# A change to a kernel

A Trainium2 kernel in raw Bass. Each change is traced through the code before it is run; then its result is given, and at the end why.

## The inputs

The reference program's inputs, by name, type and shape:

~~~text
x: float32 [3125, 128]
src: int32 [100000]
dst: int32 [100000]
L0_gnn_W1: float32 [128, 256]
L0_gnn_b1: float32 [256]
L0_gnn_W2: float32 [256, 128]
L0_gnn_b2: float32 [128]
L1_gnn_W1: float32 [128, 16]
L1_gnn_b1: float32 [16]
L1_gnn_W2: float32 [16, 128]
L1_gnn_b2: float32 [128]
L2_gnn_W: float32 [128, 128]
L2_gnn_att_src: float32 [4, 32]
L2_gnn_att_dst: float32 [4, 32]
L2_gnn_bias: float32 [128]
L2_gnn_W_res: float32 [128, 128]
L2_gnn_bn_gamma: float32 [128]
L2_gnn_bn_beta: float32 [128]
L2_gnn_bn_mean: float32 [128]
L2_gnn_bn_var: float32 [128]
L3_gnn_Wn: float32 [128, 128]
L3_gnn_bn: float32 [128]
L3_gnn_WQ: float32 [4, 128, 128]
L3_gnn_bQ: float32 [4, 128]
L3_gnn_WK: float32 [4, 128, 128]
L3_gnn_bK: float32 [4, 128]
L3_gnn_WV: float32 [4, 128, 128]
L3_gnn_bV: float32 [4, 128]
L3_gnn_WO: float32 [4, 128, 128]
L3_gnn_bO: float32 [4, 128]
L3_gnn_ln_g: float32 [4, 128]
L3_gnn_ln_b: float32 [4, 128]
L3_gnn_Wout: float32 [128, 128]
L3_gnn_bout: float32 [128]
~~~

## The kernel

This version passes the check below. Parts that the changes do not touch are left out, as marked.

~~~python
from contextlib import ExitStack
import numpy as np
import concourse.bass as bass
from concourse import mybir
FP32, BF16, FP16, I32 = mybir.dt.float32, mybir.dt.bfloat16, mybir.dt.float16, mybir.dt.int32
FP32R = mybir.dt.float32r
ALU = mybir.AluOpType
ACT = mybir.ActivationFunctionType
AX = mybir.AxisListType
N, E, D = 3125, 100000, 128
T = 125
NT = N // T
# ... lines 13 to 23 left out
W = 16
# ... lines 25 to 32 left out
        self.sem, self.n = sem, 0
# ... lines 34 to 40 left out
LANDED = 32
def load_rows(eng, out, in_, landed):
    eng.dma_start(out[0:WIDE], in_[0:WIDE]).then_inc(landed, 16)
    eng.dma_start(out[WIDE:T], in_[WIDE:T]).then_inc(landed, 16)
# ... lines 45 to 49 left out
class Norm:
    def __init__(self, sem, name, stat, x, h, spare, relu=True):
# ... lines 52 to 55 left out
    def scalar(self, act):
# ... lines 57 to 60 left out
        for t in range(self.by_act):
            last = act.activation(self.h[:, t, :], self.x[:, t, :], ACT.Relu if self.relu else ACT.Identity,
                                  bias=shift[:, t:t + 1], scale=root[:, t:t + 1])
# ... lines 64 to 66 left out
    def vector(self, dve, m, have_statistics=False):
# ... lines 68 to 83 left out
        dve.sem_inc(self.scales_ready, 1)
# ... lines 85 to 91 left out
def prepare(nc, G):
    with ExitStack() as ctx:
        sb = lambda name, shape, dt=FP32: ctx.enter_context(nc.sbuf_tensor(name, shape, dt))
        ps = lambda name, shape, dt=FP32: ctx.enter_context(nc.psum_tensor(name, shape, dt))
        sem = lambda name: ctx.enter_context(nc.semaphore(name))
# ... lines 97 to 127 left out
        turned = sem("turned")
        x, h, ident = G["x"], G["h"], G["ident"]
        norm = Norm(sem, "norm0", stat, x, h, work)
        with nc.Block() as block:
            @block.sync
            def _(sp):
# ... lines 134 to 146 left out
                load_rows(sp, x[:, :, :], G["x_in"].rearrange("(t p) d -> p t d", p=T), x_in)
# ... lines 148 to 158 left out
            def _(pool):
# ... lines 160 to 172 left out
                pool.memset(G["tiny"][:, :], TINY).then_inc(consts_ready, 1)
# ... lines 174 to 178 left out
            def _(dve):
# ... lines 180 to 196 left out
                for j in range(2):
                    for k, (bank, out) in enumerate(((key_ps, G["key"]), (sp_ps, G["place"]))):
                        dve.wait_ge(turned, 2 * j + k + 1)
# ... lines 200 to 224 left out
                dve.wait_ge(x_in, LANDED)
                norm.vector(dve, m)
            @block.tensor
            def _(pe):
                pe.wait_ge(consts_ready, 2)
                pe.wait_ge(keys_ready, 1)
                for j in range(2):
                    for bank, src in ((key_ps, d_f), (sp_ps, s_f)):
                        for i in range(PT):
                            at = j * PAIR + i * EP
                            last = pe.transpose(bank[:, j, i * ROWS:(i + 1) * ROWS], src[:, at:at + EP],
                                                ident[0:ROWS, 0:ROWS])
                        last.then_inc(turned, 1)
def build_counts(nc, G):
    BANKS = 3
    last_in_bank = [c - BANKS if c >= BANKS else max(k for k in range(NC) if k % BANKS == c) - NC for c in range(NC)]
    with ExitStack() as ctx:
        sb = lambda name, shape, dt=FP32: ctx.enter_context(nc.sbuf_tensor(name, shape, dt))
# ... lines 243 to 249 stand in the diff
        staged = sb("staged", [T, 2, WN])
        posf = sb("posf", [1, 2 * NPAIR])
        posi = sb("posi", [1, 2 * NPAIR], I32)
        shift = sb("shift", [EP, 1])
        dtile = sb("dtile", [T, T])
        deg_parts = [sb(f"deg_parts{p}", [T, NC]) for p in range(2)]
        h_tile = [sb(f"h_tile{p}", [T, D]) for p in range(2)]
        win = [ps(f"win{k}", [T, WN]) for k in range(2)]
        turn = [ps(f"turn{k}", [T, C4]) for k in range(BANKS)]
        acc = [ps(f"acc{k}", [D, C4]) for k in range(BANKS)]
        ranges, h, sums, ident, passed = G["ranges"], G["h"], G["agg"], G["ident"], G["passed"]
        hot_ready = sem("hot_ready")
        group_done = sem("group_done")
        win_copied = sem("win_copied")
        added = sem("added")
        pos_made = sem("pos_made")
        shift_made = sem("shift_made")
        zeroed = sem("zeroed")
        blk_full = sem("blk_full")
        blk_used = sem("blk_used")
        counts_out = [sem(f"counts_out{p}") for p in range(2)]
        turn_ready = sem("turn_ready")
        crow_made = sem("crow_made")
        bank_read = sem("bank_read")
        bias_made = sem("bias_made")
        bias_out = [sem(f"bias_out{p}") for p in range(2)]
        part_filled = sem("part_filled")
        part_added = sem("part_added")
        h_staged = sem("h_staged")
# ... lines 279 to 284 stand in the diff
            rounds = eng.value_load(ranges[0:1, 2:3], min_val=1, max_val=(N + W - 1) // W + 1)
            return turns, rounds
        def over_pairs(eng, b, turns, rounds, body, each_round=None, after_round=None):
            lo = eng.value_load(ranges[0:1, bass.ds(3 * b, 1)], min_val=0, max_val=NPAIR - 2)
            hi = eng.value_load(ranges[0:1, bass.ds(3 * b + 1, 1)], min_val=2, max_val=NPAIR)
            with eng.Fori(0, rounds) as _:
                if each_round:
                    each_round()
                with eng.Fori(lo, hi) as pair:
                    it = eng.snap(turns, min_val=0, max_val=2 ** 24)
                    body(pair, it)
                    eng.reg_add(turns, turns, 1)
                if after_round:
                    after_round()
        with nc.Block() as block:
            @block.sync
# ... lines 301 to 317 stand in the diff
                past = dve.alloc_register("rounds_past")
                dve.reg_mov(past, 0)
                dve.sem_inc(part_added, NC)
                dve.sem_inc(bias_made, NC)
                dve.sem_inc(shift_made, 1)
                dve.sem_inc(deg_done, 2)
                dve.sem_inc(diag_read, 1)
                lo, first, hi = (dve.alloc_register(f"pair_{k}") for k in ("lo", "first", "hi"))
                pair_no = lambda r, most: dve.snap(r, min_val=0, max_val=most)
                def made(b):
                    dve.wait_ge(shift_made, dve.snap(past, min_val=0, max_val=2 ** 24) + (b + 1))
                    dve.sem_inc(passed, 1)
                def body(pair, it):
                    for k in range(2):
                        dve.wait_ge(group_done, 2 * it + (k + 1))
                        for i in range(GT * k, GT * k + GT):
                            at = bass.ds(pair * PT + i, 1)
                            dve.tensor_scalar(hot_key[:, i, :], G["iota_win"][:, :], G["key"][:, at], shift[:, 0:1],
                                              ALU.subtract, ALU.is_equal)
# ... lines 337 to 340 left out
                def first_pair(b):
                    dve.reg_load(lo, ranges[0:1, bass.ds(3 * b, 1)])
                    dve.reg_load(hi, ranges[0:1, bass.ds(3 * b + 1, 1)])
                    made(b)
                    dve.memset(shift[:, :], 0.0).then_inc(shift_made, 1)
                    made(b + 1)
                    body(pair_no(lo, NPAIR - 2), dve.snap(turns, min_val=0, max_val=2 ** 24))
                    dve.reg_add(first, lo, 1)
                first_pair(0)
                def step(b, p, i2, final=False):
                    with dve.Fori(0, rounds) as _:
                        with dve.Fori(pair_no(first, NPAIR - 1), pair_no(hi, NPAIR)) as pair:
                            body(pair, dve.snap(turns, min_val=0, max_val=2 ** 24))
                        dve.wait_ge(hot_ready, 2 * dve.snap(turns, min_val=0, max_val=2 ** 24))
                        dve.tensor_scalar(shift[:, :], shift[:, :], float(WN), None, ALU.subtract).then_inc(shift_made, 1)
                        dve.reg_add(past, past, 1)
                        dve.reg_mov(first, lo)
                        made(b + 1)
                    if not final:
# ... lines 360 to 366 stand in the diff
                        dve.wait_ge(part_added, b * NC + (c + 1))
                        dve.tensor_tensor(sums[:, a:z], sums[:, a:z], acc[c % BANKS][:, 0:z - a], ALU.add).then_inc(part_added, 1)
                    dve.tensor_reduce(G["deg"][:, bass.ds(b, 1)], deg_parts[p][:, :], AX.X, ALU.add).then_inc(deg_done, 1)
                    dve.wait_ge(diag_ready, b + 1)
                    dve.tensor_reduce(G["selfc"][:, bass.ds(b, 1)], dtile[:, :], AX.X, ALU.add).then_inc(diag_read, 1)
                with dve.Fori(0, NT // 2) as i:
                    step(2 * i, 0, i)
                    step(2 * i + 1, 1, i)
                step(NT - 1, 0, NT // 2, final=True)
            @block.tensor
            def _(pe):
                turns, rounds = start(pe)
                pe.sem_inc(group_done, 2)
                pe.sem_inc(blk_used, 1)
                pe.sem_inc(part_filled, NC)
                def step(b, p, i2):
                    def body(pair, it):
                        for k in range(2):
                            pe.wait_ge(win_copied, 2 * it + (k + 1))
# ... lines 386 to 393 left out
                    def turn_chunk(c):
                        a, z = CHUNKS[c]
                        pe.wait_ge(bank_read, b * NC + (last_in_bank[c] + 1 + NC))
# ... lines 397 to 400 left out
                        a, z = CHUNKS[c]
                        pe.wait_ge(crow_made, b * NC + (c + 1))
                        pe.wait_ge(part_added, b * NC + (last_in_bank[c] + 1 + NC))
                        pe.matmul(acc[c % BANKS][:, 0:z - a], h_tile[p][:, :], crow[:, a:z],
                                  start=True, stop=True).then_inc(part_filled, 1)
                    turn_chunk(0)
                    for c in range(1, NC):
                        turn_chunk(c)
                        if c > 1:
                            sum_chunk(c - 2)
                    pe.wait_ge(turn_ready, b * NC + NC)
                    pe.sem_inc(blk_used, 1)
                    sum_chunk(NC - 2)
                    sum_chunk(NC - 1)
                pairs_of_blocks(pe, step)
            @block.scalar
            def _(act):
                turns, rounds = start(act)
# ... lines 419 to 424 stand in the diff
                            act.wait_ge(added, 2 * it + (k + 1))
# ... lines 426 to 439 stand in the diff
                turns, rounds = start(pool)
                past = pool.alloc_register("rounds_past")
# ... lines 442 to 447 stand in the diff
                def stage(b, p):
                    pool.tensor_copy(h_tile[p][:, :].unsqueeze(1), h[:, bass.ds(b, 1), :]).then_inc(h_staged, 1)
                stage(0, 0)
                pool.tensor_copy(posf[:, :], base[0:1, :]).then_inc(pos_made, 1)
                def step(b, p, i2, last=False):
                    def made(k):
                        pool.wait_ge(pos_made, 2 * pool.snap(past, min_val=0, max_val=2 ** 24) + (2 * b + k))
                        pool.sem_inc(passed, 1)
                    def each_round():
                        made(1)
                        pool.tensor_scalar(posi[:, :], posf[:, :], 0.0, float(W + T), ALU.max, ALU.min).then_inc(pos_made, 1)
                        pool.tensor_scalar(posf[:, :], posf[:, :], float(W), None, ALU.add).then_inc(pos_made, 1)
                        made(3)
                        pool.wait_ge(zeroed, b + 1)
                        pool.sem_inc(passed, 1)
                    def body(pair, it):
                        pos = [pool.value_load(posi[0:1, bass.ds(pair * 2 + k, 1)], min_val=0, max_val=W + T)
                               for k in range(2)]
                        for k in range(2):
                            pool.wait_ge(win_copied, 2 * it + (k + 3))
                            pool.wait_ge(added, 2 * it + (k + 2))
                            here = blk[p][:, :, bass.ds(pos[k], W)]
                            pool.tensor_tensor(here, here, staged[:, k, :].rearrange("s (t w) -> s t w", w=W), ALU.add).then_inc(added, 1)
# ... lines 471 to 475 left out
                    pool.sem_inc(blk_full, 1)
# ... lines 477 to 485 left out
                    pool.sem_inc(passed, 1)
                    stage(b + 1, 1 - p)
                    if p == 0:
                        pool.wait_ge(counts_out[1], LANDED * i2 + LANDED)
                    else:
                        pool.wait_ge(counts_out[0], LANDED * i2 + 2 * LANDED)
                    pool.wait_ge(blk_used, b + 1)
                    pool.sem_inc(passed, 1)
# ... lines 494 to 507 left out
        before = q - len(self.tiles)
# ... lines 509 to 517 left out
        at = self.first[name]
# ... lines 519 to 549 left out
def act_columns(act, banks, name, out, rows=128, func=None, bias=None, scale=1.0):
    for c, (a, z) in enumerate(CHUNKS):
        bank = banks.full(act, name, c)
        if bias is None:
            last = act.activation(out[:, a:z], bank[0:rows, 0:z - a], func or ACT.Copy, scale=scale)
        else:
            last = act.activation(out[:, a:z], bank[0:rows, 0:z - a], func or ACT.Identity, bias=bias, scale=scale)
# ... lines 557 to 560 left out
def layers_0_1(nc, G):
    HID = 16
    with ExitStack() as ctx:
        sb = lambda name, shape, dt=FP32: ctx.enter_context(nc.sbuf_tensor(name, shape, dt))
        ps = lambda name, shape, dt=FP32: ctx.enter_context(nc.psum_tensor(name, shape, dt))
        sem = lambda name: ctx.enter_context(nc.semaphore(name))
        x, h, agg, ident = G["x"], G["h"], G["agg"], G["ident"]
        cols = sb("cols0", [128, N])
        hid = [sb(f"hid{j}", [128, N]) for j in range(2)]
# ... lines 570 to 582 left out
        vcols = sb("vcols", [HID, N])
        counts = [sb(f"counts{p}", [T, N]) for p in range(2)]
# ... lines 585 to 601 left out
        with ExitStack() as mlp:
# ... lines 603 to 606 left out
            with nc.Block() as block:
# ... lines 608 to 637 left out
                def _(act):
# ... lines 639 to 641 left out
                    for j in range(2):
                        act_columns(act, banks, f"hid{j}", hid[j], func=ACT.Relu, bias=b1[:, j:j + 1])
# ... lines 644 to 646 left out
                def _(dve):
# ... lines 648 to 660 left out
                    for c in range(NC):
                        ts = tiles_of(c)
                        bank = banks.full(dve, "mlp", c)
                        here = x[:, ts[0]:ts[-1] + 1, :]
                        dve.tensor_tensor(here, here, rows_view(bank, c, D), ALU.add).then_inc(banks.read["dve"], 1)
                    banks.done(dve, "mlp")
                    norms[0].vector(dve, m)
                    dve.sem_inc(h_ready, 1)
# ... lines 669 to 671 left out
        with ExitStack() as convs:
            sum_ps = [convs.enter_context(nc.psum_tensor(f"conv_sum{c}", [HID, C4], FP32)) for c in range(NC)]
            rows_ps = convs.enter_context(nc.psum_tensor("conv_rows", [T, NT * HID], FP32))
            dve_done = sem("conv_dve_done")
            with nc.Block() as block:
                @block.sync
                def _(sp):
                    def load(t, p):
                        load_rows(sp, counts[p][:, :], G["counts_dram"][t, :, :], counts_in[p])
# ... lines 681 to 692 left out
                def _(pool):
                    for r in range(2):
                        if r:
                            pool.wait_ge(u_ready, r)
                        def stage(t, p, guard=True):
                            if guard:
                                pool.wait_ge(tile_used, NT * r + t - 1)
                                pool.sem_inc(G["passed"], 1)
# ... lines 701 to 708 left out
                def _(pe):
                    for r in range(2):
                        def tile(t, p, half, first=False, last=False):
                            pe.wait_ge(counts_in[p], LANDED * half + LANDED * ((NT + 1 - p) // 2 * r + 1))
# ... lines 713 to 735 left out
                def _(dve):
                    m = Marks(dve_done)
                    turned = rows_ps[:, :].rearrange("p (t d) -> p t d", d=HID)
                    dve.wait_ge(rows_turned, 1)
                    chain(dve, m, dve.tensor_tensor(conv[:, :, :], turned, u[:, :, :], ALU.add))
# ... lines 741 to 747 left out
                    chain(dve, m, dve.tensor_tensor(conv[:, :, :], turned, u[:, :, :], ALU.add))
                    chain(dve, m, dve.tensor_tensor(conv[:, :, :], conv[:, :, :], each(G["dinv"][:, :], HID), ALU.mult))
        with ExitStack() as soft:
            banks = bank_set(nc, soft, "l1", [("v", NC, "act"), ("y", NC, "dve")])
            dve_done = sem("l1_dve_done")
            with nc.Block() as block:
# ... lines 754 to 759 left out
                def _(act):
# ... lines 761 to 764 left out
                    act.activation(small[:, 1, :], small[:, 1, :], ACT.Ln).then_inc(soft_out, 1)
# ... lines 766 to 787 left out
class Turned:
# ... lines 789 to 791 left out
    def credit(self, eng, who):
        eng.sem_inc(self.copied[who], self.who.count(who))
# ... lines 794 to 813 left out
def graph_attention(nc, G):
    HEADS, CH, SLOPE, EPS = 4, 32, 0.2, 1e-5
# ... lines 816 to 820 left out
    with ExitStack() as ctx:
        sem = lambda name: ctx.enter_context(nc.semaphore(name))
# ... lines 823 to 832 left out
        with ExitStack() as rows_stack:
            sbr = lambda name, shape, dt=FP32: rows_stack.enter_context(nc.sbuf_tensor(name, shape, dt))
            a_row = sbr("a_row", [T, HEADS, N])
            with ExitStack() as pre:
                sb = lambda name, shape, dt=FP32: pre.enter_context(nc.sbuf_tensor(name, shape, dt))
                cols = sb("cols2", [128, N])
                vcols = sb("vcols2", [128, N])
# ... lines 840 to 843 left out
                banks = bank_set(nc, pre, "l2pre", [
                    ("h", NC, "act"), ("vcols", NC, "act"), ("vals", NC, "dve"), ("res", NC, "dve")] +
                    [(f"row{k}", NC, "act") for k in range(HEADS)] + [("own", 1, "dve")])
# ... lines 847 to 850 left out
                with nc.Block() as block:
# ... lines 852 to 865 left out
                    def _(pe):
# ... lines 867 to 874 left out
                        for k in range(HEADS):
                            pe_columns(pe, banks, f"row{k}", att_wide[:, k, :], vcols)
# ... lines 877 to 881 left out
                    def _(act):
                        act_columns(act, banks, "h", cols)
                        act_columns(act, banks, "vcols", vcols)
                        for k in range(HEADS):
                            act_columns(act, banks, f"row{k}", a_row[:, k, :], rows=T)
                    @block.vector
                    def _(dve):
                        m = Marks(pre_dve)
                        dve.wait_ge(weights_in, 160)
                        dve.tensor_copy(att_wide[:, :, :], att[:, 0:HEADS].unsqueeze(2).broadcast_to([D, HEADS, T])).then_inc(att_made, 1)
                        for name, out in (("vals", vals.rearrange("p t h w -> p t (h w)")), ("res", res)):
                            for c in range(NC):
                                ts = tiles_of(c)
                                bank = banks.full(dve, name, c)
                                dve.tensor_copy(out[:, ts[0]:ts[-1] + 1, :], rows_view(bank, c, D)).then_inc(banks.read["dve"], 1)
                        bank = banks.full(dve, "own", 0)
                        dve.tensor_copy(a_own[:, :, :], bank[0:T, 0:NT * 8].rearrange("p (t k) -> p t k", k=8)).then_inc(banks.read["dve"], 1)
                        banks.done(dve, "own", 1)
                        chain(dve, m, dve.tensor_scalar(a_long[:, :, :], a_own[:, :, 0:HEADS], 1.0 - SLOPE, None, ALU.mult))
# ... lines 901 to 907 stand in the diff
                top_done = sem("top_done")
                top_kept = sem("top_kept")
# ... lines 910 to 920 stand in the diff
                        load(NT - 1, 0)
                    @block.scalar
                    def _(act):
                        def step(b, p, i2):
                            act.wait_ge(top_done, HEADS * b + HEADS + 1)
                            act.activation(greatest[:, bass.ds(b, 1), :], top[p][:, :].unsqueeze(1), ACT.Copy).then_inc(top_kept, 1)
                        act.sem_inc(top_kept, 2)
                        pairs_of_blocks(act, step)
# ... lines 929 to 940 stand in the diff
                        pairs_of_blocks(dve, step)
        with ExitStack() as loop:
            sb = lambda name, shape, dt=FP32: loop.enter_context(nc.sbuf_tensor(name, shape, dt))
            p_row = sb("p_row", [T, HEADS, N])
            q_row = sb("q_row", [T, HEADS, N])
            rows_in = [[sem(f"rows_in{half}_{k}") for k in range(HEADS)] for half in range(2)]
            with ExitStack() as prep:
                sbp = lambda name, shape, dt=FP32: prep.enter_context(nc.sbuf_tensor(name, shape, dt))
                pq = sbp("pq", [T, 2, HEADS, NT])
                pq_turned = sbp("pq_turned", [HEADS * NT, 2, T])
                pq_ps = prep.enter_context(nc.psum_tensor("pq_ps", [HEADS * NT, 2, T], FP32))
                logit = sbp("logit", [T, NT, HEADS])
                pq_made, pq_ready, pq_copied, pq_out = sem("pq_made"), sem("pq_ready"), sem("pq_copied"), sem("pq_out")
                own_made = sem("own_made")
                prep_dve = sem("l2prep_dve")
                with nc.Block() as block:
                    @block.vector
                    def _(dve):
# ... lines 959 to 971 left out
                        dve.sem_inc(pq_made, 1)
# ... lines 973 to 988 left out
                    def _(sp):
# ... lines 990 to 992 left out
                        for half, (c0, c1) in enumerate(HALVES):
                            a, z = CHUNKS[c0][0], CHUNKS[c1 - 1][1]
                            for k in range(HEADS):
                                for j, row in enumerate((p_row, q_row)):
                                    line = G["pq_dram"][j, :, :].rearrange("(h t) p -> h (t p)", h=HEADS)[k:k + 1, a:z]
                                    load_rows(sp, row[:, k, a:z], line.broadcast_to([T, z - a]), rows_in[half][k])
# ... lines 999 to 1015 left out
            for half, (c0, c1) in enumerate(HALVES):
# ... lines 1017 to 1020 left out
                with nc.Block() as block:
                    @block.sync
                    def _(sp):
                        def load(t, p):
                            load_rows(sp, counts[p][:, 0:width], G["counts_dram"][t, :, a0:z0], counts_in[p])
# ... lines 1026 to 1035 left out
                    def _(pool):
# ... lines 1037 to 1039 left out
                        for k in BY_RELU:
                            pool.wait_ge(rows_in[half][k], 2 * LANDED)
# ... lines 1042 to 1045 left out
                        def step(t, p, guard=True):
                            add(t, 0)
                            if guard:
                                pool.wait_ge(w_used, U0 + HEADS * t - HEADS)
                                pool.sem_inc(G["passed"], 1)
# ... lines 1051 to 1059 left out
                    def _(act):
                        def exponential(t, k):
# ... lines 1062 to 1066 left out
                            act.activation(z, z, ACT.Exp, bias=at(a_short, t, k)).then_inc(exp_made, 1)
                        def relu(t, k, first=False):
                            if not first:
                                act.wait_ge(w_used, U0 + HEADS * t + (k + 1 - HEADS))
                            act.activation(z_buf[k][0:T, 0:width], p_row[:, k, a0:z0], ACT.Relu,
                                           bias=at(a_long, t, k)).then_inc(relu_made, 1)
# ... lines 1073 to 1080 left out
                        for k in BY_RELU:
                            act.wait_ge(rows_in[half][k], 2 * LANDED)
# ... lines 1083 to 1088 left out
                    def _(dve):
# ... lines 1090 to 1094 left out
                        def weight(t, p, i2, k):
                            if k == 0:
                                dve.wait_ge(counts_in[p], LANDED * i2 + LANDED * ((NT + 1 - p) // 2 * half + 1))
# ... lines 1098 to 1101 left out
                        def step(t, p, i2, first=False, last=False):
                            weight(t, p, i2, 0)
                            if first:
                                dve.wait_ge(rows_in[half][2], 2 * LANDED)
                            maximum(t, 2, first)
                            weight(t, p, i2, 1)
                            weight(t, p, i2, 2)
                            if not last:
                                maximum(t + 1, 0)
                            weight(t, p, i2, 3)
                        dve.wait_ge(rows_in[half][0], 2 * LANDED)
# ... lines 1113 to 1164 left out
        with ExitStack() as post:
# ... lines 1166 to 1175 left out
            with nc.Block() as block:
                @block.sync
                def _(sp):
                    for k, name in enumerate(("bias", "bn_gamma", "bn_beta", "bn_mean", "bn_var")):
# ... lines 1180 to 1188 left out
                def _(dve):
# ... lines 1190 to 1203 left out
                    bias, gamma, beta, mean, root = (rows[:, k, :] for k in range(5))
                    dve.wait_ge(root_out, 1)
                    chain(dve, m, dve.tensor_tensor(bias, bias, mean, ALU.subtract))
                    chain(dve, m, dve.reciprocal(root, root))
                    chain(dve, m, dve.tensor_tensor(gamma, gamma, root, ALU.mult))
                    chain(dve, m, dve.tensor_tensor(bias, bias, gamma, ALU.mult))
                    chain(dve, m, dve.tensor_tensor(beta, beta, bias, ALU.add))
# ... lines 1211 to 1218 left out
def transformer(nc, G):
    LAYERS, EPS = 4, 1e-5
    SCALE = float(1.0 / np.sqrt(D))
    S_BANKS = T_BANKS = 3
    with ExitStack() as ctx:
# ... lines 1224 to 1226 left out
        cols = sbo("cols3", [128, N])
# ... lines 1228 to 1231 left out
        def project(tag, w_src, b_src, into_x):
            with ExitStack() as pre:
# ... lines 1234 to 1239 left out
                with nc.Block() as block:
                    @block.sync
                    def _(sp):
                        sp.dma_start(w[:, :], w_src).then_inc(loaded, 16)
                        sp.dma_start(b[:, :], b_src.unsqueeze(0).broadcast_to([T, D])).then_inc(loaded, 16)
                        if into_x:
                            sp.wait_ge(added, NC)
                            load_rows(sp, G["out"].rearrange("(t p) d -> p t d", p=T), x[:, :, :], stored)
                            sp.wait_ge(stored, LANDED)
# ... lines 1249 to 1272 left out
        with ExitStack() as lctx:
# ... lines 1274 to 1277 left out
            q = sb("q", [D, N])
            k_high = sb("k_high", [D, N + 1], FP32R)
            k_low = sb("k_low", [D, N + 1], FP32R)
            vals = sb("vals3", [T, NT, D + 1])
            with nc.Fori(0, LAYERS) as l:
                used = []
                with ExitStack() as pre:
# ... lines 1285 to 1289 left out
                    k_all = pre.enter_context(nc.sbuf_tensor("k_all", [D, N], FP32))
                    used += [banks.filled, *banks.read.values(), loaded, scaled, high_made]
                    with nc.Block() as block:
                        @block.sync
                        def _(sp):
                            for j, name in enumerate(("WQ", "WK", "WV", "WO")):
                                sp.dma_start(w[:, j, :], G[f"L3_gnn_{name}"][l, :, :]).then_inc(loaded, 16)
                            for j, name in enumerate(("bQ", "bK")):
                                with nc.allow_non_contiguous_dma(reason="a bias as a column"):
# ... lines 1299 to 1302 left out
                        def _(pool):
                            pool.memset(vals[:, :, D:D + 1], 1.0)
                            for part in (k_high, k_low):
                                pool.memset(part[:, N:N + 1].bitcast(FP32), 0.0)
# ... lines 1307 to 1315 left out
                        def _(act):
                            act_columns(act, banks, "h", cols)
                            act.wait_ge(scaled, 1)
                            act_columns(act, banks, "q", q, bias=bq[:, 0:1], scale=SCALE)
# ... lines 1320 to 1324 left out
                            dve.wait_ge(loaded, 160)
                            dve.tensor_scalar(bq[:, 0:1], bq[:, 0:1], SCALE, None, ALU.mult).then_inc(scaled, 1)
                            for c, (a, z) in enumerate(CHUNKS):
                                bank = banks.full(dve, "k", c)
                                dve.tensor_scalar(k_all[:, a:z], bank[:, 0:z - a], bq[:, 1:2], None, ALU.add).then_inc(banks.read["dve"], 1)
                            for c, (a, z) in enumerate(CHUNKS):
                                dve.wait_ge(high_made, c + 1)
                                dve.tensor_tensor(k_low[:, a:z], k_all[:, a:z], k_high[:, a:z].bitcast(FP32), ALU.subtract)
                            for c in range(NC):
                                ts = tiles_of(c)
                                bank = banks.full(dve, "v", c)
                                dve.tensor_tensor(vals[:, ts[0]:ts[-1] + 1, 0:D], rows_view(bank, c, D),
                                                  rows[:, 0, :].unsqueeze(1).broadcast_to([T, len(ts), D]), ALU.add
                                                  ).then_inc(banks.read["dve"], 1)
                with ExitStack() as loop:
                    lsb = lambda name, shape, dt=FP32: loop.enter_context(nc.sbuf_tensor(name, shape, dt))
                    ps = lambda name, shape, dt=FP32: loop.enter_context(nc.psum_tensor(name, shape, dt))
                    def sem(name):
                        s = loop.enter_context(nc.semaphore(name))
# ... lines 1344 to 1350 stand in the diff
                    top = [lsb(f"atop{p}", [T, NC]) for p in range(2)]
                    neg = [lsb(f"aneg{p}", [T, 1]) for p in range(2)]
                    inv = [lsb(f"ainv{p}", [T, 1]) for p in range(2)]
                    s_ps = [ps(f"scores{k}", [T, C4]) for k in range(S_BANKS)]
                    bank = [ps(f"aturned{k}", [T, C4]) for k in range(T_BANKS)]
                    sum_ps = [ps(f"asum{p}", [T, D + 1]) for p in range(2)]
                    bias_in = [sem(f"abias_in{p}") for p in range(2)]
                    q_staged = sem("q_staged")
                    scores_ready = sem("scores_ready")
                    scores_read = sem("scores_read")
                    max_done = sem("amax_done")
                    exp_done = sem("aexp_done")
                    sum_ready = sem("asum_ready")
                    sum_read = sem("asum_read")
                    inv_done = sem("ainv_done")
                    turned = Turned(T_BANKS, sem("aturned_ready"), {k: sem(f"acopied_{k}") for k in ("act", "dve")},
                                    ACT_COPIES["attention"])
                    AHEAD = 2
                    def ahead(b, p, c, act_on):
                        to, q, c = (b + 1, 1 - p, c + AHEAD) if c + AHEAD < NC else (b + 2, p, c + AHEAD - NC)
                        if not (isinstance(to, int) and to >= NT):
                            act_on(to, q, c)
                    def over_blocks(eng, step):
                        with eng.Fori(0, NT // 2 - 1) as i:
                            step(2 * i, 0)
                            step(2 * i + 1, 1)
                        for b in range(NT - 3, NT):
                            step(b, b % 2)
                    with nc.Block() as block:
                        @block.sync
# ... lines 1381 to 1387 stand in the diff
                            def step(b, p, i2):
                                pool.wait_ge(scores_read, b * NC + 1)
                                pool.sem_inc(G["passed"], 1)
                                pool.tensor_copy(q_high[p][:, :], q[:, bass.ds(b * T, T)]).then_inc(q_staged, 1)
                                pool.wait_ge(q_staged, 2 * b + 1)
                                pool.sem_inc(G["passed"], 1)
                                pool.tensor_tensor(q_low[p][:, :], q[:, bass.ds(b * T, T)], q_high[p][:, :].bitcast(FP32),
                                                   ALU.subtract).then_inc(q_staged, 1)
                            pairs_of_blocks(pool, step)
                            pool.tensor_tensor(h[:, :, :], h[:, :, :], every(rows[:, 1, :]), ALU.add)
                        @block.tensor
                        def _(pe):
                            pe.sem_inc(turned.ready, 2 * NC)
                            def scores(b, p, c):
                                a, z = CHUNKS[c]
                                if c == 0:
                                    pe.wait_ge(q_staged, 2 * b + 2)
                                before = c - S_BANKS if c >= S_BANKS else max(k for k in range(NC) if k % S_BANKS == c) - NC
                                pe.wait_ge(scores_read, b * NC + (before + 1 + NC))
                                z += (z - a) % 2
                                terms = ((q_high, k_low), (q_low, k_high), (q_high, k_high))
                                for n, (left, right) in enumerate(terms):
                                    last = pe.matmul(s_ps[c % S_BANKS][:, 0:z - a], left[p][:, :], right[:, a:z],
                                                     start=(n == 0), stop=(n == len(terms) - 1))
                                last.then_inc(scores_ready, 1)
                            def weigh(b, p, c):
                                if c == 0:
                                    pe.wait_ge(sum_read, b + 1)
                                turned.wait_copied(pe, b, c)
# ... lines 1417 to 1421 left out
                            def turn(b, p, c):
                                pe.wait_ge(exp_done, b * NC + (c + 1))
                                turned.wait_free(pe, b, c)
                                for j, t in enumerate(tiles_of(c)):
                                    last = pe.transpose(bank[c % T_BANKS][:, j * T:(j + 1) * T], row[p][:, t * T:(t + 1) * T], ident[0:T, 0:T])
                                last.then_inc(turned.ready, 1)
# ... lines 1428 to 1440 left out
                        def _(act):
                            turned.credit(act, "act")
                            act.preload_act_table(ACT.Exp)
                            def exponential(b, p, c):
# ... lines 1445 to 1447 left out
                                act.activation(row[p][:, a:z], row[p][:, a:z], ACT.Exp, bias=neg[p][:, :]).then_inc(exp_done, 1)
                            def step(b, p):
                                for c in range(AHEAD, NC):
                                    exponential(b, p, c)
                                    if c in (2, 4):
                                        turned.copy(act, "act", b, c - 1, bank[(c - 1) % T_BANKS], wcol[(c - 1) % T_BANKS])
                                if not (isinstance(b, int) and b == NT - 1):
                                    for c in range(AHEAD):
                                        exponential(b + 1, 1 - p, c)
                                turned.copy(act, "act", b, 5, bank[5 % T_BANKS], wcol[5 % T_BANKS])
                            for c in range(AHEAD):
                                exponential(0, 0, c)
                            over_blocks(act, step)
                        @block.vector
                        def _(dve):
                            turned.credit(dve, "dve")
                            dve.sem_inc(scores_read, NC)
                            dve.sem_inc(sum_read, 2)
# ... lines 1466 to 1476 stand in the diff
                                    dve.wait_ge(scores_read, b * NC + 2 * NC)
                                    dve.sem_inc(G["passed"], 1)
                                    dve.tensor_reduce(neg[p][:, :], top[p][:, :], AX.X, ALU.max, negate=True).then_inc(max_done, 1)
                            def finish(b, p):
                                dve.wait_ge(sum_ready, b + 1)
                                dve.reciprocal(inv[p][:, :], sum_ps[p][:, D:D + 1]).then_inc(inv_done, 1)
                                dve.wait_ge(inv_done, b + 1)
                                dve.tensor_scalar(msg[:, bass.ds(b, 1), :], sum_ps[p][:, 0:D].unsqueeze(1), inv[p][:, :],
                                                  G["has_in"][:, bass.ds(b, 1)], ALU.mult, ALU.mult).then_inc(sum_read, 1)
                            def step(b, p):
                                for c in range(NC):
                                    ahead(b, p, c, maximum)
                                    if c not in ACT_COPIES["attention"]:
                                        turned.copy(dve, "dve", b, c, bank[c % T_BANKS], wcol[c % T_BANKS])
                                finish(b, p)
                            for c in range(NC):
                                maximum(0, 0, c)
                            for c in range(AHEAD):
                                maximum(1, 1, c)
                            over_blocks(dve, step)
                with ExitStack() as post:
# ... lines 1498 to 1505 left out
                    with nc.Block() as block:
# ... lines 1507 to 1524 left out
                        def _(dve):
# ... lines 1526 to 1538 left out
                            dve.sem_inc(normed, 1)
# ... lines 1540 to 1549 left out
          "L2_gnn_W", "L2_gnn_att_src", "L2_gnn_att_dst", "L2_gnn_bias", "L2_gnn_W_res",
          "L2_gnn_bn_gamma", "L2_gnn_bn_beta", "L2_gnn_bn_mean", "L2_gnn_bn_var",
          "L3_gnn_Wn", "L3_gnn_bn", "L3_gnn_WQ", "L3_gnn_bQ", "L3_gnn_WK", "L3_gnn_bK",
          "L3_gnn_WV", "L3_gnn_bV", "L3_gnn_WO", "L3_gnn_bO", "L3_gnn_ln_g", "L3_gnn_ln_b",
          "L3_gnn_Wout", "L3_gnn_bout"]
def program(nc, ins, out):
    with ExitStack() as ctx:
        sb = lambda name, shape, dt=FP32: ctx.enter_context(nc.sbuf_tensor(name, shape, dt))
        dram = lambda name, shape, dt=FP32: nc.dram_tensor(name, shape, dt).ap()
        G = dict(ins)
        G["x_in"], G["out"] = ins["x"], out
        G["x"] = sb("x", [T, NT, D])
        G["h_mem"] = sb("h_mem", [T, NT * 132])
        G["h"] = G["h_mem"][:, 0:NT * D].rearrange("p (t d) -> p t d", d=D)
        G["agg"] = sb("agg", [128, NT * 132])
        G["deg"] = sb("deg", [T, NT])
        G["selfc"] = sb("selfc", [T, NT])
        G["ident"] = sb("ident", [128, 128])
        G["dinv"] = sb("dinv", [T, NT])
# ... lines 1569 to 1575 stand in the diff
            G["key"] = se("key", [EP, PT * NPAIR])
            G["place"] = se("place", [EP, PT * NPAIR])
            G["gmin"] = se("gmin", [1, 2 * NPAIR])
            G["ranges"] = se("ranges", [1, 3 * NT], I32)
            G["iota_win"] = se("iota_win", [EP, WN], FP16)
            G["iota_t"] = se("iota_t", [EP, T], FP16)
            G["tiny"] = se("tiny", [128, 1])
            G["mm_dram"] = dram("mm_dram", [2, 2 * NPAIR])
            G["tab_dram"] = dram("tab_dram", [NT, 3], I32)
            prepare(nc, G)
            build_counts(nc, G)
        layers_0_1(nc, G)
        graph_attention(nc, G)
        transformer(nc, G)
def kernel(**inputs):
    from concourse import bacc
    from concourse.bass_utils import run_bass_kernel_spmd
    nc = bacc.Bacc("TRN2", target_bir_lowering=False, num_devices=1)
    arrays, ins = {}, {}
# ... lines 1595 to 1598 left out
    out = nc.dram_tensor("out", (N, D), FP32, kind="ExternalOutput").ap()
    program(nc, ins, out)
    return run_bass_kernel_spmd(nc, [arrays], core_ids=[0]).results[0]["out"]
~~~

## The check

Each version is built for the chip and then run in the instruction-level simulator with its race detector on. The run must end, and the outputs must be finite and agree with the reference within bounds. A version can fail by a data race, a semaphore race, a deadlock, NaN or inf, wrong values, a read of memory that it has not written, or a refusal by the build. The simulator fills memory that was never written with NaN and refuses most reads of bytes that still belong to an earlier tile. The race detector takes semaphore waits and drains, with what follows from them, as order. Queue order serves between TensorE's matmuls and transposes, except in the row-tile case below; on another engine it does not order a compute instruction's write after an earlier compute instruction's read, whatever the distance. It also counts as data races, when nothing orders them, two engines on one PSUM bank and 32-partition quadrant, reads included; two matmuls from different row tiles of one tiling mode into one bank and quadrant; and two Pool instructions in which different Q7 cores both read or both write the same 16 partitions, the cores being counted from each operand's start partition. A wait on an engine's compute instruction covers its earlier compute instructions. Most reads of SBUF or PSUM bytes last written under another tensor's name are refused, padding included.

## Change 1, to the kernel above

~~~diff
--- before.py
+++ after.py
@@ -243,7 +243,7 @@
         ps = lambda name, shape, dt=FP32: ctx.enter_context(nc.psum_tensor(name, shape, dt))
         sem = lambda name: ctx.enter_context(nc.semaphore(name))
         blk = [sb(f"blk{p}", [T, NT, SLOTS]) for p in range(2)]
-        lnrow = [sb(f"lnrow{p}", [T, N]) for p in range(2)]
+        lnrow = [sb(f"lnrow{p}", [128, N]) for p in range(2)]
         crow = sb("crow", [T, N])
         hot_key = sb("hot_key", [EP, PT, WN], BF16)
         hot_place = sb("hot_place", [EP, PT, T], BF16)
@@ -279,6 +279,7 @@
         deg_done = sem("deg_done")
         diag_ready = sem("diag_ready")
         diag_read = sem("diag_read")
+        rows_cleared = sem("rows_cleared")
         def start(eng):
             turns = eng.alloc_register("turns")
             eng.reg_mov(turns, 0)
@@ -301,17 +302,17 @@
             def _(sp):
                 for p in range(2):
                     sp.sem_inc(counts_out[p], LANDED)
-                    sp.sem_inc(bias_out[p], LANDED)
+                    sp.sem_inc(bias_out[p], 16)
                 def step(b, p, i2):
                     sp.wait_ge(blk_full, b + 1)
                     load_rows(sp, G["counts_dram"][:, :, bass.ds(b * T, T)].rearrange("t s d -> s t d"), blk[p][:, :, W:W + T], counts_out[p])
                     sp.wait_ge(bias_made, b * NC + 2 * NC)
-                    load_rows(sp, G["bias_dram"][b, :, :], lnrow[p][:, :], bias_out[p])
+                    sp.dma_start(G["bias_dram"][b, :, :], lnrow[p][:, :]).then_inc(bias_out[p], 16)
                 pairs_of_blocks(sp, step)
                 for p in range(2):
                     blocks = (NT + 1 - p) // 2
                     sp.wait_ge(counts_out[p], LANDED * (blocks + 1))
-                    sp.wait_ge(bias_out[p], LANDED * (blocks + 1))
+                    sp.wait_ge(bias_out[p], 16 * (blocks + 1))
             @block.vector
             def _(dve):
                 turns, rounds = start(dve)
@@ -360,7 +361,7 @@
                         first_pair(b + 1)
                     for c, (a, z) in enumerate(CHUNKS):
                         dve.wait_ge(bank_read, b * NC + (c + 1 + NC))
-                        here = lnrow[p][:, a:z]
+                        here = lnrow[p][0:T, a:z]
                         dve.scalar_tensor_tensor(out=here, in0=here, scalar=-NO_EDGE, in1=here, op0=ALU.mult, op1=ALU.min
                                                  ).then_inc(bias_made, 1)
                         dve.wait_ge(part_filled, b * NC + (c + 1 + NC))
@@ -419,6 +420,7 @@
                 act.sem_inc(win_copied, 2)
                 act.sem_inc(bank_read, NC)
                 act.preload_act_table(ACT.Ln)
+                act.wait_ge(rows_cleared, 2)
                 def step(b, p, i2):
                     def body(pair, it):
                         for k in range(2):
@@ -426,14 +428,14 @@
                             act.wait_ge(group_done, 2 * it + (k + 3))
                             act.activation(staged[:, k, :], win[k][:, :], ACT.Copy).then_inc(win_copied, 1)
                     over_pairs(act, b, turns, rounds, body)
-                    act.wait_ge(bias_out[p], LANDED * i2 + LANDED)
+                    act.wait_ge(bias_out[p], 16 * i2 + 16)
                     act.wait_ge(deg_done, b + 1)
                     for c, (a, z) in enumerate(CHUNKS):
                         turned = turn[c % BANKS][:, 0:z - a]
                         act.wait_ge(turn_ready, b * NC + (c + 1))
                         act.wait_ge(part_filled, b * NC + (c + 1))
                         act.activation(crow[:, a:z], turned, ACT.Copy, accum_out=deg_parts[p][:, c:c + 1]).then_inc(crow_made, 1)
-                        act.activation(lnrow[p][:, a:z], turned, ACT.Ln, bias=G["tiny"][0:T, :], scale=2.0).then_inc(bank_read, 1)
+                        act.activation(lnrow[p][0:T, a:z], turned, ACT.Ln, bias=G["tiny"][0:T, :], scale=2.0).then_inc(bank_read, 1)
                 pairs_of_blocks(act, step)
             @block.gpsimd
             def _(pool):
@@ -442,6 +444,10 @@
                 pool.reg_mov(past, 0)
                 pool.sem_inc(added, 2)
                 base = G["gmin"]
+                pool.memset(lnrow[0][96:128, :], 0.0).then_inc(rows_cleared, 1)
+                pool.wait_ge(rows_cleared, 1)
+                pool.memset(lnrow[1][96:128, :], 0.0).then_inc(rows_cleared, 1)
+                pool.wait_ge(rows_cleared, 2)
                 def clear(p):
                     pool.memset(blk[p][:, :, :], 0.0).then_inc(zeroed, 1)
                 clear(0)
@@ -901,7 +907,7 @@
                         chain(dve, m, dve.tensor_scalar(a_short[:, :, :], a_own[:, :, 0:HEADS], SLOPE, None, ALU.mult))
             with ExitStack() as maxima:
                 sb = lambda name, shape, dt=FP32: maxima.enter_context(nc.sbuf_tensor(name, shape, dt))
-                bias = [sb(f"bias{p}", [T, N]) for p in range(2)]
+                bias = [sb(f"bias{p}", [128, N]) for p in range(2)]
                 masked = [sb(f"masked{k}", [T, N]) for k in range(2)]
                 top = [sb(f"top{p}", [T, HEADS]) for p in range(2)]
                 bias_in = [sem(f"bias_in{p}") for p in range(2)]
@@ -910,11 +916,11 @@
                 with nc.Block() as block:
                     @block.sync
                     def _(sp):
-                        load_rows(sp, bias[0][:, :], G["bias_dram"][0, :, :], bias_in[0])
-                        load_rows(sp, bias[1][:, :], G["bias_dram"][1, :, :], bias_in[1])
+                        sp.dma_start(bias[0][:, :], G["bias_dram"][0, :, :]).then_inc(bias_in[0], 16)
+                        sp.dma_start(bias[1][:, :], G["bias_dram"][1, :, :]).then_inc(bias_in[1], 16)
                         def load(b, p):
                             sp.wait_ge(top_done, HEADS * b - HEADS + 1)
-                            load_rows(sp, bias[p][:, :], G["bias_dram"][b, :, :], bias_in[p])
+                            sp.dma_start(bias[p][:, :], G["bias_dram"][b, :, :]).then_inc(bias_in[p], 16)
                         with sp.Fori(1, NT // 2) as i:
                             load(2 * i, 0)
                             load(2 * i + 1, 1)
@@ -929,12 +935,12 @@
                     @block.vector
                     def _(dve):
                         def step(b, p, i2):
-                            dve.wait_ge(bias_in[p], LANDED * i2 + LANDED)
+                            dve.wait_ge(bias_in[p], 16 * i2 + 16)
                             dve.wait_ge(top_kept, b + 1)
                             for k in range(HEADS):
                                 dve.wait_ge(top_done, HEADS * b + (k + 1))
                                 dve.sem_inc(G["passed"], 1)
-                                dve.tensor_tensor_reduce(out=masked[k % 2][:, :], in0=a_row[:, k, :], in1=bias[p][:, :], scale=1.0,
+                                dve.tensor_tensor_reduce(out=masked[k % 2][:, :], in0=a_row[:, k, :], in1=bias[p][0:T, :], scale=1.0,
                                                          scalar=-3.0e38, op0=ALU.add, op1=ALU.max,
                                                          accum_out=top[p][:, k:k + 1]).then_inc(top_done, 1)
                         dve.sem_inc(top_done, 1)
@@ -1344,7 +1350,7 @@
                         used.append(s)
                         return s
                     row = [lsb(f"arow{p}", [T, N]) for p in range(2)]
-                    bias = [lsb(f"abias{p}", [T, N]) for p in range(2)]
+                    bias = [lsb(f"abias{p}", [128, N]) for p in range(2)]
                     wcol = [lsb(f"awcol{k}", [T, C4]) for k in range(T_BANKS)]
                     q_high = [lsb(f"q_high{p}", [D, T], FP32R) for p in range(2)]
                     q_low = [lsb(f"q_low{p}", [D, T], FP32R) for p in range(2)]
@@ -1381,7 +1387,7 @@
                         def _(sp):
                             def step(b, p, i2):
                                 sp.wait_ge(scores_read, b * NC + 1)
-                                load_rows(sp, bias[p][:, :], G["bias_dram"][b, :, :], bias_in[p])
+                                sp.dma_start(bias[p][:, :], G["bias_dram"][b, :, :]).then_inc(bias_in[p], 16)
                             pairs_of_blocks(sp, step)
                         @block.gpsimd
                         def _(pool):
@@ -1466,11 +1472,11 @@
                             def maximum(b, p, c):
                                 a, z = CHUNKS[c]
                                 if c == 0:
-                                    dve.wait_ge(bias_in[p], LANDED // 2 * (b - p) + LANDED)
+                                    dve.wait_ge(bias_in[p], 8 * (b - p) + 16)
                                 dve.wait_ge(turned.ready, b * NC + (c + 1))
                                 dve.wait_ge(scores_ready, b * NC + (c + 1))
                                 dve.sem_inc(G["passed"], 1)
-                                dve.tensor_tensor_reduce(out=row[p][:, a:z], in0=s_ps[c % S_BANKS][:, 0:z - a], in1=bias[p][:, a:z],
+                                dve.tensor_tensor_reduce(out=row[p][:, a:z], in0=s_ps[c % S_BANKS][:, 0:z - a], in1=bias[p][0:T, a:z],
                                                          scale=1.0, scalar=-3.0e38, op0=ALU.add, op1=ALU.max,
                                                          accum_out=top[p][:, c:c + 1]).then_inc(scores_read, 1)
                                 if c == NC - 1:
@@ -1569,7 +1575,7 @@
         G["has_in"] = sb("has_in", [T, NT])
         G["passed"] = ctx.enter_context(nc.semaphore("passed"))
         G["counts_dram"] = dram("counts_dram", [NT, T, N])
-        G["bias_dram"] = dram("bias_dram", [NT, T, N])
+        G["bias_dram"] = dram("bias_dram", [NT, 128, N])
         G["pq_dram"] = dram("pq_dram", [2, 4 * NT, T])
         with ExitStack() as edges:
             se = lambda name, shape, dt=FP32: edges.enter_context(nc.sbuf_tensor(name, shape, dt))
~~~

### Trace

1. Hunks in order.
 - `lnrow` becomes `[128, N]` from `[T, N]` (T = 125, N = 3125, FP32).
 - New semaphore `rows_cleared`.
 - SP in `build_counts`: the `bias_out` credit goes from 32 to 16, the store becomes one 128-row DMA incrementing by 16, and the final wait is `16 * (blocks + 1)`.
 - DVE: `here = lnrow[p][0:T, a:z]`.
 - ACT: `wait_ge(rows_cleared, 2)` before its blocks, wait `16 * i2 + 16`, and Ln output `lnrow[p][0:T, a:z]`.
 - Pool: two memsets of `lnrow[.][96:128, :]`, each with an increment and a wait.
 - Maxima: `bias` is `[128, N]`, single loads of 16, DVE wait `16 * i2 + 16`, operand `bias[p][0:T, :]`.
 - Transformer: `abias` is `[128, N]`, single load of 16, wait `8 * (b - p) + 16`, operand `bias[p][0:T, a:z]`.
 - `bias_dram` becomes `[NT, 128, N]`.

2. Space. Do three more partitions cost bytes? An SBUF tensor of fewer partitions already reserves its free bytes on all 128. Each row stays 3125 * 4 = 12500 bytes, so SBUF use does not grow. DRAM grows by 25 * 3 * 12500 bytes, under 1 MB.

3. Who writes rows 125 to 127 of `lnrow` before the store reads them? `pool.memset(lnrow[0][96:128, :], 0.0)` and its twin for slot 1 write partitions 96 to 127 over all 3125 columns, under the tensor's own name. ACT and DVE write 0 to 124. Together every byte of 128 rows is written.

4. Is the memset legal? Partition 96 is a quadrant start, 32 partitions reach exactly 127, the memory is SBUF and the dtype FP32. Pool has no rule against that.

5. Rows 96 to 124 are written by both Pool and ACT. What orders them? ACT executes `act.wait_ge(rows_cleared, 2)` before `step`; `rows_cleared` receives exactly two increments of 1, each on a memset. The value 2 means both completed. ACT's first lnrow write is far later, so a zero cannot land over a logarithm.

6. Does SP's DMA see the memset as ordered, given SP never waits on `rows_cleared`? Block 0: memsets, then ACT's wait at 2, then ACT's Ln increments `bank_read`; DVE waits `bank_read >= c + 1 + NC` before its in-place op, which increments `bias_made`; SP waits `bias_made >= 2 * NC` (credit NC plus NC ops). For block 1 the same chain holds on slot 1. The order follows through semaphores all the way.

7. Pool cores. With cores counted from an operand's start, a memset at 96 puts core 0 on 96-111 and core 1 on 112-127. `clear(0)` starts at 0 and puts cores 6 and 7 on those. Is that a conflict? The first pair share starts, hence cores, and have `wait_ge(rows_cleared, 1)` between them. Then `pool.wait_ge(rows_cleared, 2)` stands directly before `clear(0)`. The Trainium skill says consecutive Pool instructions are no barrier between Q7 cores and calls for a wait on the producer's completion semaphore; that wait is here. `stage(0, 0)` and the `posf` copy come after `clear(0)` on the same queue, behind that wait. Before the memsets Pool issues only register work and `sem_inc(added, 2)` in this block.

8. Deadlock from the new waits? Pool's memsets depend on nothing. ACT's credits `win_copied` and `bank_read` are issued before its new wait, and Pool needs no ACT result until after `clear(0)`. Both waits are reached.

9. `bias_out` counts. Credit 16. Slot 0: block 0 (i2 = 0) waits 16, met by credit; block 2 (i2 = 1) waits 32, credit plus block 0's store; block 24 (i2 = 12) waits 208, credit plus 12 stores. Final: p = 0 has 13 blocks, 16 * 14 = 224; p = 1 has 12, 16 * 13 = 208. Can two DMAs on one semaphore mix partial counts? The store of block b + 2 needs `bias_made` of b + 2, which follows ACT's wait for block b's store. One is in flight per semaphore, so a full 16 means landed.

10. Maxima loads. SP loads blocks 0 and 1 on separate semaphores; DVE waits 16 at i2 = 0. For b = 2, SP waits `top_done >= 5`: credit 1 plus block 0's four reductions, so slot 0 is free. DVE at block 2 waits 32. The last, b = 24, waits `top_done >= 93` = 1 + 92, covering blocks 0 to 22; DVE waits 16 * 13 = 208. The previous load was waited for by DVE before those `top_done` counts, so no two share a semaphore in flight.

11. Is bias fully written before use? All 128 rows of each `bias_dram[b]` are stored, and SP's closing waits on `bias_out` hold the block to 224 and 208, so the later loads read written, landed DRAM. DVE reads only rows 0 to 124 against `a_row` of 125 rows: shapes agree, both SBUF inputs starting at 0.

12. Transformer. Old wait 16 * (b - p) + 32, new 8 * (b - p) + 16. b = 0 and 1: 16. b = 2: 32. b = 23, p = 1: 192, twelve loads. b = 24: 208, thirteen loads. SP for b = 2 waits `scores_read >= 2 * NC + 1`, with credit NC: block 1's first reduction, which DVE issues after block 0's; a wait covers earlier ones. `scores_read` for block b - 1 follows DVE's wait on block b - 2's load. One load in flight per slot. `sem` appends these semaphores to `used`; the reset lines are left out and unaltered by the diff.

13. DMA form. 128 rows on both sides give 16 engines, HWDGE, no cast, one contiguous row each, far below 65,535 descriptors per engine. Source and destination shapes are both [128, 3125].

14. Remaining users of `bias_dram`: every printed use is in a changed hunk; left-out lines cannot be checked. Values in rows 0 to 124 are the same as before, and rows 125 to 127 are zeros never used in compute.

15. Weighing. No fault was found. The riskiest new access is the offset-96 memset, against both ACT's rows and the Pool cores of `clear(0)`; `act.wait_ge(rows_cleared, 2)` and `pool.wait_ge(rows_cleared, 2)` close it. The version is expected to pass.

Verdict before the run: it passes the check (chance of passing: 88 in 100).

### Result

The version passed the check. It also gave the right result on a Trainium2 chip.

## Why change 1 passed

A near version failed with a data race:

~~~text
RaceCondition: Serialization hazard (Pool instruction with Q7 core 0 writing SBUF partitions 96-111 then Pool instruction with Q7 core 6 writing SBUF partitions 96-111): the earlier instruction is Pool instruction #16 and engine Pool is only synchronized with Pool instructions through #14 when the current instruction issues; two Q7 cores both reading, or both writing, the same 16 SBUF partitions at the same time can corrupt data and hang the Pool engine (seen on trn2 hardware). Make the Pool engine wait for the earlier instruction's completion before it issues the current one.
Earlier instruction:
[cut]
~~~

From that version to this one:

~~~diff
--- before.py
+++ after.py
@@ -445,6 +445,8 @@
                 pool.sem_inc(added, 2)
                 base = G["gmin"]
-                for p in range(2):
-                    pool.memset(lnrow[p][96:128, :], 0.0).then_inc(rows_cleared, 1)
+                pool.memset(lnrow[0][96:128, :], 0.0).then_inc(rows_cleared, 1)
+                pool.wait_ge(rows_cleared, 1)
+                pool.memset(lnrow[1][96:128, :], 0.0).then_inc(rows_cleared, 1)
+                pool.wait_ge(rows_cleared, 2)
                 def clear(p):
                     pool.memset(blk[p][:, :, :], 0.0).then_inc(zeroed, 1)
~~~

The easiest place to break was the pair of new Pool memsets directly before `clear(0)`. Each `pool.memset(lnrow[p][96:128, :], 0.0)` starts at partition 96, so core 0 writes 96-111. `pool.memset(blk[p][:, :, :], 0.0)` starts at partition 0, so core 6 writes 96-111. The bytes differ, but the 16 partitions are the same. The rule comes from the message: two Q7 cores must not both write the same 16 partitions at once, and Pool must wait for the earlier instruction's completion. The skill page adds that consecutive Pool instructions are no barrier between cores.

The near version issued both memsets in a loop without waits. Its message names core 0 and then core 6 on 96-111, with Pool synchronized only through #14 when #16 was the earlier instruction. The pair is likely the `lnrow[1]` memset and `clear(0)`. `pool.wait_ge(rows_cleared, 2)` orders exactly this, since both increments are attached to the memsets.

The two new memsets share a start, hence the same core for each group, so the message does not require `pool.wait_ge(rows_cleared, 1)` between them. A version without that line alone was not run.

The trace in hindsight. The forecast was right. Step 7 decided it: it counted cores 0 and 1 for the memset at 96, cores 6 and 7 for `clear(0)`, and closed the pair with `pool.wait_ge(rows_cleared, 2)`. The near version's message confirms that mapping for core 0 and core 6. The semaphore totals recount correctly: 224 and 208 for the stores, 93 and 208 for the last maxima block, 192 and 208 in the transformer. Steps 12 and 14 touched left-out lines, the semaphore reset and unseen uses of `bias_dram`, and said so; the pass settles those two doubts for the simulator, and this version's right result was seen on the chip as well.

To carry over. When a Pool instruction is added on a slice that does not start at partition 0, count the Q7 cores from its start and compare them with its Pool neighbours, even on different tensors. Where different cores write the same 16 partitions, look for a Pool wait or drain that covers the earlier instruction's completion.
